# A change to a kernel

A Trainium2 kernel in raw Bass. Each change is traced through the code before it is run; then its result is given, and at the end why.

## The inputs

From the reference program:

~~~python
kernel_name = 'mk_adaln_attn_ffn_d1_seqx_r4_553b1d'
~~~

The reference program's inputs, by name, type and shape:

~~~text
x: float32 [8, 512, 256]
cond_1024: float32 [8, 256]
L0_cond_Wx: float32 [256, 256]
L0_cond_Wh: float32 [256, 256]
L0_cond_b: float32 [256]
L0_attn_A_log: float32 [64]
L0_attn_D: float32 [256]
L0_attn_C_re: float32 [256, 64]
L0_attn_C_im: float32 [256, 64]
L0_attn_log_dt: float32 [256]
L0_cond2_W_f: float32 [256, 256]
L0_cond2_b_f: float32 [256]
L0_cond2_W_i: float32 [256, 256]
L0_cond2_b_i: float32 [256]
L0_cond2_W_h: float32 [256, 256]
L0_cond2_b_h: float32 [256]
L0_ffn_router_w: float32 [256, 16]
L0_ffn_router_b: float32 [16]
L0_ffn_w_gate: float32 [16, 256, 352]
L0_ffn_w_up: float32 [16, 256, 352]
L0_ffn_w_down: float32 [16, 352, 256]
L0_ffn_sw_gate: float32 [256, 352]
L0_ffn_sw_up: float32 [256, 352]
L0_ffn_sw_down: float32 [352, 256]
~~~

## The kernel

This version passes the check below. Parts that the changes do not touch are left out, as marked.

~~~python
from contextlib import ExitStack
import concourse.bass as bass
from concourse import mybir
F32 = mybir.dt.float32
I32 = mybir.dt.int32
BF16 = mybir.dt.bfloat16
F32R = mybir.dt.float32r
ACT = mybir.ActivationFunctionType
ALU = mybir.AluOpType
AX = mybir.AxisListType
P = 128
B, S, D = 8, 512, 256
C = D // P
TB = S // P
R = B * TB
Q = 32
J = P // Q
W = D // J
G = 8
NST = 64
HB = 64
NB = S // HB
RB = B * NB
CP = 8
NCH = P // CP
IT = S // G // 2
KP = P // IT
F = 352
FT = [(0, 128), (128, 128), (256, 96)]
NE, K = 16, 2
CAP = int(-(-1.25 * B * S * K // NE))
CT = CAP // P
HALF = CAP // 2
DX = D + 2
XG = 2 * CT * DX
XGP = -(-XG // 8) * 8
EW = 2 * C * F + 3 * D
N = B * S
PIECES = NE
EPS = 1e-8
WARM = 8
GR = 2 * TB
NGR = R // GR
TURNS = [[(0, t, 6, t) for t in range(4)], [(1, t, 7, t) for t in range(4)], [(c, 4, 6, c) for c in range(2)]]
EARLY = 4
AHEAD = EARLY - 1
def build(nc, x_tok, x_steps, h0_gate, wx_d, wh_d, b_rec_d, pack_d,
          gate_w, gate_b, router_w, router_b, sh_gate, sh_up, sh_down, ex_gate, ex_up, ex_down,
          ident_d, tri_d, resets_d, iota_e_d, out):
    k_pad = nc.dram_tensor("k_pad", [D, 2 * HB], F32).ap()
    slots_in = nc.dram_tensor("slots_in", [NE * CAP, DX], F32).ap()
    with ExitStack() as ctx:
        def sb(name, shape, dt=F32):
            return ctx.enter_context(nc.sbuf_tensor(name, shape, dt))
        def sem(name):
            return ctx.enter_context(nc.semaphore(name))
# ... lines 57 to 61 left out
        h0r, a_bc, a_q, dt_q, c_q, d_k, masks, consts, iota_t, resets_t, rows_to = [pack[:, sum(sizes[:n]):sum(sizes[:n + 1])] for n in range(len(sizes))]
# ... lines 63 to 65 left out
        lam = sb("lam", [P, P])
# ... lines 67 to 81 left out
        wx = shared.enter_context(nc.sbuf_tensor("wx", [P, C, D], F32))
        wh = shared.enter_context(nc.sbuf_tensor("wh", [P, C, D], F32))
        gw = shared.enter_context(nc.sbuf_tensor("gw", [P, 3, C, D], F32))
        big = shared.enter_context(nc.sbuf_tensor("big", [P, R * D], F32))
# ... lines 86 to 88 left out
        tok = shared.enter_context(nc.sbuf_tensor("tok", [P, R * DX], F32))
        u_tok = tok[:, 0:R * D].rearrange("p (c r) -> p c r", r=RB)
        hid_tok = tok[:, :].rearrange("p (r d) -> p r d", d=DX)
        mid = shared.enter_context(nc.sbuf_tensor("mid", [P, R * D], F32))
        x1T = mid[:, :].rearrange("p (c r t) -> p c r t", c=C, t=P)
        blank = mid[:, 0:CT * DX].rearrange("p (t d) -> p t d", t=CT)
        arena = shared.enter_context(nc.sbuf_tensor("arena", [P, 11776], F32))
        def part(at, shape):
            n = 1
            for s in shape:
                n *= s
            v = arena[:, at:at + n]
            if len(shape) == 2:
                return v.rearrange("p (a b) -> p a b", a=shape[0])
            if len(shape) == 3:
                return v.rearrange("p (a b c) -> p a b c", a=shape[0], b=shape[1])
            if len(shape) == 4:
                return v.rearrange("p (a b c d) -> p a b c d", a=shape[0], b=shape[1], c=shape[2])
            return v
        tz = mid[:, :].rearrange("p (c t) -> p c t", t=HB)
        qd = part(0, [P, HB])
        pw = part(8192, [2, CP, NST])
        xc = part(9216, [2, CP, RB])
        hring = part(9216, [2 * G, C, B])
        pair = part(9728, [2, P])
        d0 = part(10240, [2, CP, RB])
# ... lines 115 to 126 left out
        def in_mid(at):
            return mid[:, at:at + 512]
# ... lines 129 to 142 left out
        def place(name, shape, dt=F32R):
            return taken.enter_context(nc.sbuf_tensor(name, shape, dt))
        OLD = 5 * C * D
# ... lines 146 to 176 left out
        GU = 2 * C * F
        def one_back(i, z):
            return i - 1 + z, 1 - z
        def one_on(i, z):
            return i + z, 1 - z
# ... lines 182 to 185 left out
        ps = ctx.enter_context(nc.psum_tensor("ps", [P, 8, 512], F32))
# ... lines 187 to 192 left out
        (s_first, s_const, s_x, s_ps0, s_zero, s_dtm, s_dta, s_lam, s_kq, s_kqe, s_kc, s_qd, s_kmm, s_kev, s_xdone, s_hist,
         s_utr, s_uev, s_uea, s_sz, s_pa, s_pe, s_d0, s_tz, s_tmm, s_xc, s_qmm, s_x1, s_c, s_out,
         s_x1tr, s_x1ev, s_fmm, s_cmm, s_fi, s_sa, s_ic, s_ln, s_dif, s_ex, s_hid, s_htr, s_hev, s_hadd, s_lg, s_z, s_e, s_cnt, s_rank, s_idx, s_wt,
         s_sw, s_swhi, s_swlo, s_gu, s_shhi, s_shlo, s_sahi, s_salo, s_smm, s_ssil, s_sact, s_sdn, s_sacc, s_sc, s_zf,
         s_blank, s_rows, s_dest, s_xtr, s_xhi, s_xev, s_whg, s_wlg, s_whd, s_wld, s_emm, s_esil, s_eact, s_ehi, s_elo, s_edn, s_eev) = [sems[n] for n in names]
        s_xs = [sem("s_xs0"), sem("s_xs1")]
        s_kst = sem("s_kst")
        s_state = sem("s_state")
        s_late = sem("s_late")
        s_ident = sem("s_ident")
        s_slot = sem("s_slot")
        s_pair = sem("s_pair")
        s_sum = [sem("s_sum0"), sem("s_sum1")]
        s_h = [sem("s_h0"), sem("s_h1")]
        s_yst = [sem("s_yst0"), sem("s_yst1")]
        s_ewg = [sem("s_ewg0"), sem("s_ewg1")]
        s_ewd = [sem("s_ewd0"), sem("s_ewd1")]
        s_xg = [sem("s_xg0"), sem("s_xg1")]
        block = ctx.enter_context(nc.Block())
        first = ((wx, wx_d), (brow, b_rec_d))
        late = ((tri, tri_d), (h0g, h0_gate), (gw, gate_w), (gb, gate_b), (rw, router_w), (rb, router_b),
                (resets, resets_d), (iota_e, iota_e_d))
        FIRST_LOADED, LOADED, LATE = 16 * len(first), 16, 16 * len(late)
        NT = 2 * C
        LATER = (2, 3, 5, 7)
        NIN = 3 * (C + 1)
        INPUTS = {1: (0, 1), 2: (1, 3), 3: (3, 4), 4: (4, 6), 5: (6, 7), 6: (7, NIN)}
        def gate_bank(t, q):
            return (2 * t) % 6 + q if q < 2 else 2 + t
        def shared_banks(nf):
            if nf < 3 * AHEAD:
                return ((0, 1), (4, 5), (4, 5))[nf % 3]
            return nf % 2, 2 + nf % 2
        def sums_at(bank, t, o):
            if o == 0:
                at = B * (G // 2 * (t % 2) + t // 2)
                return ps[:, bank, at:at + B]
            return ps[:, LATER[2 * bank + t % 2], B * (t // 2):B * (t // 2) + B]
        def columns(j, o):
            return slice(P * o + Q * j, P * o + Q * j + Q)
        def slot_of(tb):
            return (tb + 1) % NB
        def u_out(copy, bank, b0, columns_of_b):
            n = 4 if bank != 6 else 2
            return copy(u_tok.rearrange("p c (b t) -> p c b t", t=NB)[:, :, b0, columns_of_b], ps[:, bank, 0:n * P].rearrange("p (b c) -> p c b", b=n))
        @block.sync
        def _(sp):
# ... lines 240 to 244 left out
            sp.wait_ge(s_zero, 1)
            sp.dma_start(k_pad[:, 0:HB].rearrange("(c p) t -> p c t", p=P), zero[:, 0:C * HB].rearrange("p (c t) -> p c t", c=C)).then_inc(s_kst, 16)
            sp.wait_ge(s_kst, 16)
            kv = k_pad[:, HB:2 * HB].rearrange("(k i c) t -> k i c t", k=C, c=KP)
            def ahead(i, z):
                sp.wait_ge(s_xdone, 2 * i + z + 1)
                sp.dma_start(xst[:, z], x_steps[bass.ds(2 * i + 2 + z, 1)].rearrange("o p k t b -> (o p) k t b")).then_inc(s_xs[z], 16)
            def kernel_home(i):
                sp.wait_ge(s_kev, i + 1)
                for k in range(C):
                    sp.dma_start(kv[k, bass.ds(i, 1)].rearrange("o c t -> (o c) t"), ksb[KP * k:KP * k + KP]).then_inc(s_kst, 16)
# ... lines 256 to 268 left out
            def toeplitz(m):
                for k in range(C):
                    sp.dma_start(tz[HB * k:HB * k + HB, bass.ds(m * CP, CP)], kt[k][:, bass.ds(m * CP, CP)]).then_inc(s_tz, 16)
            sp.wait_ge(s_zf, 16 * NE)
            with sp.Fori(PIECES + 1, IT) as i:
                ahead(i, 0)
                sp.wait_ge(s_kst, 16 * C * i + 16)
                toeplitz(i - (PIECES + 1))
                ahead(i, 1)
                kernel_home(i)
            sp.wait_ge(s_kst, 16 * C * IT + 16)
            for k in range(C):
                sp.dma_start(tz[HB * k:HB * k + HB, P - CP:P], kt[k][:, P - CP:P]).then_inc(s_tz, 16)
            sp.wait_ge(s_x1, NCH + 2)
            sp.dma_start(swg, sh_gate).then_inc(s_sw, 16)
            sp.dma_start(swu, sh_up).then_inc(s_sw, 16)
            sp.dma_start(swd, sh_down).then_inc(s_sw, 16)
            def gate_up_weights(z, e):
                sp.dma_start(gate_of(ew[:, z]), ex_gate[bass.ds(e, 1)].rearrange("o p c f -> (o p) c f")).then_inc(s_ewg[z], 16)
                sp.dma_start(up_of(ew[:, z]), ex_up[bass.ds(e, 1)].rearrange("o p c f -> (o p) c f")).then_inc(s_ewg[z], 16)
            def down_weights(z, e):
                sp.dma_start(down_of(ew[:, z]), ex_down[bass.ds(e, 1)].rearrange("o p c f -> (o p) c f")).then_inc(s_ewd[z], 16)
            def inputs(z, e):
                sp.dma_start(xg[:, z], slots_in[bass.ds(e * CAP, CAP)].rearrange("(t p) d -> p t d", p=P)).then_inc(s_xg[z], 16)
# ... lines 293 to 296 left out
            def first_sum(b):
                sp.wait_ge(s_sacc, b + 1)
                sp.wait_ge(s_hadd, b + 1)
                sp.dma_start(home[:, TB * b:TB * b + TB], xtok[:, TB * b:TB * b + TB]).then_inc(s_out, 16)
# ... lines 301 to 321 left out
        def _(pool):
# ... lines 323 to 325 left out
            def kernel_args(i):
                d = dta_q[:, bass.ds(KP * i, KP)]
                pool.tensor_tensor(kq, d.unsqueeze(2).to_broadcast([P, KP, HB]), iota_t.unsqueeze(1).to_broadcast([P, KP, HB]), ALU.mult).then_inc(s_kq, 1)
            def power_args(m):
                pool.tensor_tensor(pw[:, m % 2], dt_q[:, CP * m:CP * m + CP].unsqueeze(2).to_broadcast([P, CP, NST]),
                                   a_bc.unsqueeze(1).to_broadcast([P, CP, NST]), ALU.mult).then_inc(s_pa, 1)
            pool.wait_ge(s_const, LOADED)
            pool.wait_ge(s_rows, 1)
            pool.tensor_copy(blank[:, :, D], rows_to[:, R:R + CT]).then_inc(s_blank, 1)
            pool.wait_ge(s_dta, 1)
            kernel_args(0)
            pool.wait_ge(s_dtm, 3)
            for m in range(2):
                power_args(m)
            pool.wait_ge(s_lam, 1)
            for m in range(2):
                pool.tensor_tensor(d0[:, m], lam[:, CP * m:CP * m + CP].unsqueeze(2).to_broadcast([P, CP, RB]),
                                   resets_t.unsqueeze(1).to_broadcast([P, CP, RB]), ALU.mult).then_inc(s_d0, 1)
            zeros = zero[:, 0:C * G * B].rearrange("p (k t b) -> p k t b", k=C, b=B)
            def keep(tb, i, half):
                group = hring[:, G * half:G * half + G][:, ::-1].rearrange("p t k b -> p k t b")
                pool.wait_ge(s_zero, 1)
                pool.wait_ge(s_h[0], 2 * G * i + G * half + G + 1)
                pool.wait_ge(s_h[1], 2 * G * i + G * half + G + 1)
                pool.tensor_tensor(uT[:, slot_of(tb)].rearrange("p b k t -> p k t b")[:, :, bass.ds(i * (-2 * G) + (HB * (tb + 1) - G - G * half), G), :], group, zeros, ALU.add).then_inc(s_hist, 1)
            for tb in range(NB):
                with pool.Fori(IT // NB * tb, IT // NB * (tb + 1)) as i:
                    keep(tb, i, 0)
                    pool.wait_ge(s_zero, 1)
                    pool.wait_ge(s_kmm, i + 1)
                    pool.wait_ge(s_qd, i + 1)
                    kernel_args(i + 1)
                    keep(tb, i, 1)
            for m in range(2, NCH):
                pool.wait_ge(s_zero, 1)
                pool.wait_ge(s_tmm, m - 1)
                power_args(m)
            pool.wait_ge(s_zf, 16 * NE)
            for g in range(NGR):
                rows = slice(GR * g, GR * (g + 1))
                pool.wait_ge(s_hev, 4 * g + 4)
                pool.wait_ge(s_wt, g + 1)
                pool.tensor_copy(hid_tok[:, rows, D], rows_to[:, rows])
                for k in range(K):
                    if k >= 1:
                        pool.wait_ge(s_sc, 16 * GR * (K * g + k))
                    pool.tensor_copy(hid_tok[:, rows, D + 1], wt[:, k, rows]).then_inc(s_rows, 1)
                    pool.wait_ge(s_rows, K * g + k + 2)
                    for r in range(GR * g, GR * (g + 1)):
                        pool.indirect_dma_start(out=slots_in[:, :], out_offset=bass.IndirectOffsetOnAxis(ap=idx[:, k, r:r + 1], axis=0),
                                                in_=hid_tok[:, r, :], in_offset=None, bounds_check=NE * CAP - 1, oob_is_err=False).then_inc(s_sc, 16)
            def rows_of(i, z):
                pool.wait_ge(s_xg[z], 16 * i + 16)
                if i > 0:
                    pool.wait_ge(s_yst[z], 16 * CT * i)
                pool.wait_ge(s_zero, 1)
                pool.tensor_copy(share[:, z], xg[:, z, :, D + 1])
                pool.tensor_copy(dest[:, z], xg[:, z, :, D]).then_inc(s_dest, 1)
            def results_home(i, z):
                pool.wait_ge(s_dest, 2 * i + z + 1)
                if i + z > 0:
                    pool.wait_ge(s_yst[1 - z], 16 * CT * (i + z))
                for t in range(CT):
                    pool.wait_ge(s_eev, 10 * i + 5 * z + t + 1)
                    pool.wait_ge(s_zero, 1)
                    pool.indirect_dma_start(out=out[:, :], out_offset=bass.IndirectOffsetOnAxis(ap=dest[:, z, t:t + 1], axis=0),
                                            in_=yo[:, z, t], in_offset=None, bounds_check=N + CAP - 1, oob_is_err=True, compute_op=ALU.add).then_inc(s_yst[z], 16)
            pool.wait_ge(s_smm, 3 * B)
            pool.wait_ge(s_out, 16 * B)
# ... lines 395 to 400 left out
        def _(pe):
            pe.wait_ge(s_zero, 1)
            zero16 = zero[:].bitcast(BF16)
            def keep_up(columns):
                nc.tensor.matmul(ps[:, 6, 0:columns], zero16[:, 0:P], zero16[:, 0:columns], start=True, stop=True)
            def keep_groups_up(columns):
                for j in range(J):
                    nc.tensor.matmul(ps[Q * j:Q * j + Q, 6, 0:columns], zero16[:, 0:Q], zero16[:, 0:columns], start=True, stop=True, tile_position=(0, Q * j))
            def kernel_sums(half):
                for c in range(KP // 2 * half, KP // 2 * half + KP // 2):
                    last = nc.tensor.matmul(ps[0:C * KP, 4, 0:HB], cblk[:, c], kq[:, c], start=c == 0, stop=c == KP - 1, skip_group_check=True, tile_position=(0, 0))
                if half == 1:
                    last.then_inc(s_kmm, 1)
            def two_turned(i):
                pe.wait_ge(s_pair, i + 1)
                for j in range(2):
                    last = nc.tensor.transpose(ps[:, 6, P * j:P * j + P], pair[:, j], ident[:])
                last.then_inc(s_utr, 1)
# ... lines 419 to 431 left out
            def state_product(bank, t, o, k, groups):
                n = bank * G + t
                for j in groups:
                    last = nc.tensor.matmul(sums_at(bank, t, o)[Q * j:Q * j + Q], wh[:, k, columns(j, o)], hring[:, (n - 1) % (2 * G), k],
                                            start=False, stop=k == C - 1, skip_group_check=True, tile_position=(0, Q * j))
                return last
# ... lines 438 to 445 left out
            def steps(i, bank):
                for t in range(G):
                    n = bank * G + t
                    pe.wait_ge(s_h[0], 2 * G * i + n + 1)
                    state_product(bank, t, 0, 0, range(J))
                    state_product(bank, t, 1, 0, range(J // 2))
                    pe.wait_ge(s_h[1], 2 * G * i + n + 1)
                    state_product(bank, t, 0, 1, range(J)).then_inc(s_sum[0], 1)
                    state_product(bank, t, 1, 0, range(J // 2, J))
                    state_product(bank, t, 1, 1, range(J)).then_inc(s_sum[1], 1)
                    for u in range(*INPUTS.get(t, (0, 0))):
                        if u == 1:
                            pe.wait_ge(s_xs[1 - bank], 16 * i + 16 + 16 * bank)
                        last = inputs_summed(1 - bank, u)
                        if u == NIN - 1:
                            last.then_inc(s_xdone, 1)
                    if n in (0, 2, 10, 12, 14):
                        if n == 10:
                            pe.wait_ge(s_uev, i + 1)
                        keep_groups_up(192)
                    if n == 4:
                        pe.wait_ge(s_ident, 16)
                        two_turned(i)
                    if n == G - 1:
                        pe.wait_ge(s_kqe, i + 1)
                        pe.wait_ge(s_kc, i + 1)
                        kernel_sums(0)
                    if n == G:
                        kernel_sums(1)
            pe.wait_ge(s_state, 16)
            with pe.Fori(0, IT) as i:
                for bank in range(2):
                    steps(i, bank)
            pe.wait_ge(s_hist, 2 * IT + 2)
            pe.wait_ge(s_kev, IT)
            pe.wait_ge(s_late, LATE)
            for bq in range(2):
                for b in range(4):
                    last = nc.tensor.transpose(ps[:, 2 + bq, b * P:(b + 1) * P], uTp[:, 4 * bq + b], ident[:])
                last.then_inc(s_utr, 1)
            def rows_of_half(k):
                return slice(HB * k, HB * k + HB)
            def block_states(m):
                z = m % 2
                pe.wait_ge(s_pe, m + 1)
                if m >= 2:
                    pe.wait_ge(s_xc, m - 1)
                for c in range(CP):
                    for k in range(C):
                        to = ps[rows_of_half(k), z, RB * c:RB * c + RB].rearrange("p (b t) -> p b t", t=NB)[:, :, 1:NB]
                        last = nc.tensor.matmul(to, pw[rows_of_half(k), z, c], u_tok[rows_of_half(k), CP * m + c].rearrange("p (b t) -> p b t", t=NB)[:, :, 0:NB - 1],
                                                start=True, stop=True, skip_group_check=True, tile_position=(HB * k, HB * k))
                last.then_inc(s_tmm, 1)
            def to_tokens(m, c, k, odd):
                return ps[rows_of_half(odd), 2 + 2 * (m % 2) + k, 0:R * CP].rearrange("p (r c) -> p r c", c=CP)[:, :, c]
            def own_block(m):
                if m >= 2:
                    pe.wait_ge(s_x1, m + 1)
                for c in range(CP):
                    for k in range(C):
                        for odd in range(2):
                            nc.tensor.matmul(to_tokens(m, c, k, odd), tz[rows_of_half(k), CP * m + c], u_tok[rows_of_half(k), CP * m + c].rearrange("p (r e) -> p r e", e=2)[:, :, odd],
                                             start=c == 0, stop=False, skip_group_check=True, tile_position=(HB * k, HB * odd))
            def carried(m):
                pe.wait_ge(s_xc, m + 1)
                for c in range(CP):
                    for k in range(C):
                        for odd in range(2):
                            last = nc.tensor.matmul(to_tokens(m, c, k, odd), qd[rows_of_half(k), CP * m + c], xc[rows_of_half(k), m % 2, c].rearrange("p (r e) -> p r e", e=2)[:, :, odd],
                                                    start=False, stop=True, skip_group_check=True, tile_position=(HB * k, HB * odd))
                last.then_inc(s_qmm, 1)
            pe.wait_ge(s_uev, IT + 1)
            pe.wait_ge(s_uea, 1)
            pe.wait_ge(s_sz, 1)
            block_states(0)
            pe.wait_ge(s_tz, 16 * C * NCH)
            pe.wait_ge(s_qd, IT)
            for m in range(NCH):
                if m + 1 < NCH:
                    block_states(m + 1)
                own_block(m)
                carried(m)
            def x1_turned(b):
                for c in range(C):
                    if b == 6:
                        pe.wait_ge(*((s_hev, 3), (s_idx, 1))[c])
                    elif b >= 1:
                        pe.wait_ge(s_x1ev, 2 * (b - 1) + c + 1)
                    for tb in range(TB):
                        last = nc.tensor.transpose(ps[:, 6 + c, tb * P:(tb + 1) * P], xtok[:, 4 * b + tb, c * P:(c + 1) * P], ident[:])
                    last.then_inc(s_x1tr, 1)
# ... lines 537 to 550 left out
            def logits(g):
                if 2 * g + 5 < B:
                    pe.wait_ge(s_x1ev, 2 * (2 * g + 5) + 1)
                else:
                    pe.wait_ge(s_hev, 4 * g - 1)
                pe.wait_ge(s_hid, 4 * g + 4)
                for c in range(C):
                    for j in range(J):
                        last = nc.tensor.matmul(ps[Q * j:Q * j + Q, 6, 0:GR * Q].rearrange("p (r q) -> p r q", q=Q), rw[:, c],
                                                hidT[:, c, GR * g:GR * g + GR, Q * j:Q * j + Q], start=c == 0, stop=c == C - 1,
                                                skip_group_check=True, tile_position=(0, Q * j))
                last.then_inc(s_lg, 1)
            def ranks(g):
                pe.wait_ge(s_cnt, g + 1)
                pe.wait_ge(s_hev, 4 * g + 4)
                for h in range(2):
                    last = nc.tensor.matmul(ps[:, 7, h * GR * NE:(h + 1) * GR * NE], tri[:, h], rt[g][:, 9], start=True, stop=True)
                last.then_inc(s_rank, 1)
            def gate_sum(n, q):
                b, z = n // C, n % C
                for c in range(C):
                    last = nc.tensor.matmul(ps[:, gate_bank(n % NT, q), :], gw[:, q, c, z * P:(z + 1) * P], x1T[:, c, 4 * b:4 * b + 4, :].rearrange("p r t -> p (r t)"), start=c == 0, stop=c == C - 1)
                return last
# ... lines 574 to 589 left out
            def candidate(n):
                t = n % NT
                pe.wait_ge(s_fi, 2 * (n - t) + (4 if t < 2 else 6))
                gate_sum(n, 2).then_inc(s_cmm, 1)
            def shared_gate_up(b, f):
# ... lines 595 to 621 left out
            def inputs_turned(i, z, units):
                pe.wait_ge(s_xg[z], 16 * i + 16)
                for u in units:
                    if u == 2:
                        pe.wait_ge(s_xev, 6 * i + 3 * z + 1)
                    for c, t, bank, at in TURNS[u]:
                        last = nc.tensor.transpose(ps[:, bank, at * P:(at + 1) * P], xg[:, z, t, c * P:(c + 1) * P], ident[:])
                    last.then_inc(s_xtr, 1)
# ... lines 630 to 703 left out
            def down(i, z, first, turn=None):
                pe.wait_ge(s_wld, 2 * i + z + 1)
                for t in range(CT):
                    pe.wait_ge(s_elo, 12 * i + 6 * z + (3 if (t + 1) * P <= HALF else 6))
                    if not (first and t < 2):
                        pe.wait_ge(s_eev, 10 * i + 5 * z + t - 1)
# ... lines 710 to 717 left out
            def expert(i, z, first, second, more):
                if not first:
                    gate_up(i, z, False)
                if more:
                    inputs_turned(*one_on(i, z), (0, 1))
                if first:
                    inputs_turned(*one_on(i, z), (2,))
                else:
                    down(*one_back(i, z), second, one_on(i, z) if more else None)
# ... lines 727 to 748 left out
        def _(act):
# ... lines 750 to 752 left out
            act.wait_ge(s_const, LOADED)
            nc.scalar.activation(a_bc[:], a_bc[:], ACT.Exp).then_inc(s_dtm, 1)
            nc.scalar.activation(a_q[:], a_q[:], ACT.Exp).then_inc(s_dtm, 1)
            nc.scalar.activation(dt_q[:], dt_q[:], ACT.Exp).then_inc(s_dtm, 1)
            act.wait_ge(s_dta, 1)
            nc.scalar.activation(lam[:], dta_q[:, 0:P], ACT.Exp, scale=-float(HB)).then_inc(s_lam, 1)
            def steps(i):
                for n in range(2 * G):
                    if n % G == 0:
                        act.wait_ge(s_hist, 2 * i + n // G + 1)
                    for o in range(C):
                        act.wait_ge(s_sum[o], 2 * G * i + n + 1)
                        nc.scalar.activation(hring[:, n, o], sums_at(n // G, n % G, o), ACT.Tanh).then_inc(s_h[o], 1)
                    if n in (2, 3):
                        if n == 2:
                            act.wait_ge(s_kq, i + 1)
                        half = kq[:, KP // 2 * (n - 2):KP // 2 * (n - 1)]
                        last = nc.scalar.activation(half, half, ACT.Exp)
                        if n == 3:
                            last.then_inc(s_kqe, 1)
            with act.Fori(0, IT) as i:
                steps(i)
            def powers(m):
                act.wait_ge(s_pa, m + 1)
                nc.scalar.activation(pw[:, m % 2], pw[:, m % 2], ACT.Exp, scale=consts[:, 4:5]).then_inc(s_pe, 1)
            def block_decays(m):
                act.wait_ge(s_xc, m - 1)
                for c in range(CP):
                    last = nc.scalar.activation(d0[:, m % 2, c], resets_t, ACT.Copy, scale=lam[:, CP * m + c:CP * m + c + 1])
                last.then_inc(s_d0, 1)
            powers(0)
            act.wait_ge(s_utr, IT + 2)
            u_out(lambda to, v: nc.scalar.activation(to, v, ACT.Copy), 3, slice(4, 8), NB - 1).then_inc(s_uea, 1)
            powers(1)
            act.wait_ge(s_lam, 1)
            for m in range(2, NCH):
                block_decays(m)
                powers(m)
            act.preload_act_table(ACT.Sigmoid)
            def x1_out(b):
                for c in range(C):
                    act.wait_ge(s_zero, 1)
                    act.wait_ge(s_x1tr, 2 * b + c + 1)
                    nc.scalar.activation(x1T[:, c, bass.ds(TB * b, TB), :], ps[:, 6 + c, :].rearrange("p (r t) -> p r t", r=TB), ACT.Copy).then_inc(s_x1ev, 1)
            def gates(n):
                t, z = n % NT, n % C
                act.wait_ge(s_fmm, n + 1)
                if n >= NT:
                    act.wait_ge(s_hid, n - NT + 1)
                for q in range(2):
                    nc.scalar.activation(gbuf[:, t, q], ps[:, gate_bank(t, q), :], ACT.Sigmoid, bias=gb[:, q, z:z + 1]).then_inc(s_fi, 1)
            def logarithms(n):
                t = n % NT
                act.wait_ge(s_sa, n + 1)
                nc.scalar.activation(gbuf[:, t, 0], gbuf[:, t, 0], ACT.Ln, bias=consts[:, 6:7])
                nc.scalar.activation(gbuf[:, t, 2], gbuf[:, t, 2], ACT.Ln, bias=consts[:, 5:6]).then_inc(s_ln, 1)
            def exponentials(n):
                t = n % NT
                act.wait_ge(s_dif, n + 1)
                nc.scalar.activation(gbuf[:, t, 2], gbuf[:, t, 2], ACT.Exp).then_inc(s_ex, 1)
                total = gbuf[:, t, 3, 0:1]
                nc.scalar.activation(gbuf[:, t, 0, 0:S - 1], gbuf[:, t, 3, 1:S], ACT.Exp, scale=-1.0, bias=total)
                nc.scalar.activation(gbuf[:, t, 0, S - 1:S], total, ACT.Exp).then_inc(s_ex, 1)
            def hid_out(b):
                for c in range(C):
                    act.wait_ge(s_zero, 1)
                    act.wait_ge(s_htr, 2 * b + c + 1)
                    nc.scalar.activation(hid_tok[:, bass.ds(TB * b, TB), c * P:(c + 1) * P], ps[:, 6 + c, :].rearrange("p (r d) -> p r d", r=TB), ACT.Copy).then_inc(s_hev, 1)
            def route_exponentials(g):
                act.wait_ge(s_z, g + 1)
                nc.scalar.activation(rt[g][:, 2], rt[g][:, 1], ACT.Exp).then_inc(s_e, 1)
            def gate_up_out(b, f):
                nf, fw = 3 * b + f, FT[f][1]
                act.wait_ge(s_smm, nf + (1 if nf < 3 * AHEAD - 1 else 2))
                gate, up = shared_banks(nf)
                nc.scalar.activation(gate_raw[b][f][0:fw], ps[0:fw, gate, :], ACT.Copy)
                nc.scalar.activation(up_raw[b][f][0:fw], ps[0:fw, up, :], ACT.Copy).then_inc(s_gu, 1)
            act.wait_ge(s_zf, 16 * NE)
            x1_out(0)
# ... lines 832 to 853 left out
            def ahead_silu(nf):
                b, f = nf // 3, nf % 3
                fw = FT[f][1]
                act.wait_ge(s_gu, nf + 1)
                nc.scalar.activation(gate_raw[b][f][0:fw], gate_raw[b][f][0:fw], ACT.Silu).then_inc(s_ssil, 1)
            def shared_silu(nf):
                fw = FT[nf % 3][1]
                act.wait_ge(s_smm, nf + 1)
                if nf >= 3 * EARLY + 2:
                    act.wait_ge(s_salo, nf - 3 * EARLY - 1)
                elif nf >= 3 * AHEAD + 2:
                    act.wait_ge(s_sact, nf - 1)
                nc.scalar.activation(ssil[nf % 2][0:fw], ps[0:fw, shared_banks(nf)[0], :], ACT.Silu).then_inc(s_ssil, 1)
            def gate_up_hi(i, z, part):
                if part == 0:
                    act.wait_ge(s_ewg[z], 32 * i + 32)
                at = (gate_of, up_of)[part]
                last = nc.scalar.activation(at(ew_hi[:, z]), at(ew[:, z]), ACT.Copy)
                if part == 1:
                    last.then_inc(s_whg, 1)
            def down_hi(i, z, wait):
                act.wait_ge(s_ewd[z], 16 * i + 16)
                if wait:
                    act.wait_ge(s_edn, 10 * i + 5 * z - 5)
                nc.scalar.activation(down_of(ew_hi[:, z]), down_of(ew[:, z]), ACT.Copy).then_inc(s_whd, 1)
            def inputs_hi(i, z, units):
                for u in units:
                    act.wait_ge(s_xtr, 6 * i + 3 * z + u + 1)
                    c, t, bank, at = TURNS[u][0]
                    n = len(TURNS[u])
                    if u < 2:
                        ins = nc.scalar.activation(xgT_hi[:, u, 0:n * P], ps[:, bank, 0:n * P], ACT.Copy)
                    else:
                        ins = nc.scalar.activation(xgT_hi[:, :, t * P:(t + 1) * P], ps[:, bank, at * P:(at + n) * P].rearrange("p (c t) -> p c t", c=C), ACT.Copy)
                    ins.then_inc(s_xhi, 1)
            def results_out(i, z, wait, turn=None):
                act.wait_ge(s_dest, 2 * i + z + 1)
                for t in range(CT):
                    act.wait_ge(s_edn, 10 * i + 5 * z + t + 1)
                    if wait and t == 0:
                        act.wait_ge(s_yst[z], 16 * CT * i)
                    nc.scalar.activation(yo[:, z, t], ps[:, 4 + (z + t) % 2, 0:D], ACT.Copy, scale=share[:, z, t:t + 1]).then_inc(s_eev, 1)
                    if turn is not None and t == 2:
                        inputs_hi(*turn, (2,))
            def expert(i, z, first, second, third, more, last=False):
                def product_hi(m):
                    hf, f = m // 3, m % 3
                    fw = FT[f][1]
                    act.wait_ge(s_eact, 12 * i + 6 * z + m + 1)
                    nc.scalar.activation(eact_hi[z][0:fw, f, hf * HALF:(hf + 1) * HALF], eprod[0:fw, m % 2], ACT.Copy).then_inc(s_ehi, 1)
# ... lines 904 to 925 left out
            def shared_hidden_hi(b):
                if b == EARLY:
                    act.wait_ge(s_hid, 2 * B)
                nc.scalar.activation(sh_hi[b % 2][:], hidT[:, :, 4 * b:4 * b + 4, :].rearrange("p c r t -> p c (r t)"), ACT.Copy).then_inc(s_shhi, 1)
            def shared_product_hi(nf):
                b, f = nf // 3, nf % 3
                fw = FT[f][1]
                act.wait_ge(s_sact, nf + 1)
                if f == 0:
                    act.wait_ge(s_sdn, b)
                nc.scalar.activation(sact_hi[0:fw, f], ssil[nf % 2][0:fw], ACT.Copy).then_inc(s_sahi, 1)
            for nf in range(3 * AHEAD):
                ahead_silu(nf)
# ... lines 939 to 944 left out
            act.wait_ge(s_sw, 48)
            nc.scalar.activation(sw_hi[:], sw, ACT.Copy).then_inc(s_swhi, 1)
            shared_hidden_hi(EARLY)
            shared_silu(3 * AHEAD + 2)
# ... lines 949 to 977 left out
        def _(dve):
            chain = [0]
            def link(ins):
                ins.then_inc(s_c, 1)
                chain[0] = chain[0] + 1
                dve.wait_ge(s_c, chain[0])
            nc.vector.memset(ones, 1.0)
            nc.vector.memset(ps[:, 0:5], 0.0).then_inc(s_ps0, 1)
            nc.vector.memset(xc[:, 1, CP // 2:], 0.0).then_inc(s_hist, 2)
            dve.wait_ge(s_const, LOADED)
            for k in range(C):
                nc.vector.tensor_copy(hring[:, 2 * G - 1, k], h0r[:, k]).then_inc(s_h[k], 1)
            nc.vector.memset(spare[:, G * B:2 * G * B], 0.0).then_inc(s_x1, 2)
            dve.wait_ge(s_dtm, 3)
            nc.vector.tensor_tensor(dta_q[:], dt_q, a_q.to_broadcast([P, P + KP]), ALU.mult).then_inc(s_dta, 1)
            def kernel_states(i):
                c = c_q[:, bass.ds(KP * i, KP)]
                nc.vector.tensor_tensor(cblk, c.unsqueeze(2).to_broadcast([P, KP, C * KP]), masks, ALU.mult).then_inc(s_kc, 1)
            def decays_out(i):
                dve.wait_ge(s_kqe, i + 1)
                c = c_q[:, bass.ds(KP * i, KP)]
                nc.vector.tensor_tensor(qd[:, bass.ds(KP * i, KP)], kq, c.unsqueeze(2).to_broadcast([P, KP, HB]), ALU.mult).then_inc(s_qd, 1)
            def kernel_out(i):
                dve.wait_ge(s_kmm, i + 1)
                dve.wait_ge(s_kst, 16 * C * i + 16)
                rows = slice(0, C * KP)
                nc.vector.tensor_scalar(ksb[rows, 1:HB], ps[rows, 4, 1:HB], 1.0, None, ALU.mult)
                nc.vector.tensor_tensor(ksb[rows, 0:1], ps[rows, 4, 0:1], d_k[rows, bass.ds(i, 1)], ALU.add).then_inc(s_kev, 1)
            def copied(to, v):
                return nc.vector.tensor_copy(to, v)
            dve.wait_ge(s_slot, 1)
            for tb in range(NB):
                with dve.Fori(IT // NB * tb, IT // NB * (tb + 1)) as i:
                    dve.wait_ge(s_hist, 2 * i + 2)
                    nc.vector.tensor_copy(pair, uTp[:, bass.ds(2 * i, 2)]).then_inc(s_pair, 1)
                    kernel_states(i)
                    decays_out(i)
                    dve.wait_ge(s_utr, i + 1)
                    u_out(copied, 6, bass.ds(2 * i - 2 * (IT // NB) * tb, 2), max(tb, 1) - 1).then_inc(s_uev, 1)
                    kernel_out(i)
            for o in range(C):
                dve.wait_ge(s_h[o], S + 1)
            nc.vector.memset(ps[:, 0:2].rearrange("p n (c t) -> p (n c) t", t=NB)[:, :, 0], 0.0).then_inc(s_sz, 1)
            dve.wait_ge(s_utr, IT + 1)
            u_out(copied, 2, slice(0, 4), NB - 1).then_inc(s_uev, 1)
            def carry(m):
                dve.wait_ge(s_tmm, m + 1)
                dve.wait_ge(s_d0, m + 1)
                if m >= 2:
                    dve.wait_ge(s_qmm, m - 1)
                z = m % 2
                nc.vector.tensor_tensor_scan(xc[:, z].rearrange("p c r -> p (c r)"), d0[:, z].rearrange("p c r -> p (c r)"), ps[:, z, :], 0.0, ALU.mult, ALU.add).then_inc(s_xc, 1)
            def add_x(m):
                dve.wait_ge(s_qmm, m + 1)
                at = 2 + 2 * (m % 2)
                xv = xtok[:].rearrange("p r (k c) -> p k r c", k=C)[:, :, :, CP * m:CP * m + CP]
                nc.vector.tensor_tensor(xv, ps[:, at:at + 2, 0:R * CP].rearrange("p k (r c) -> p k r c", c=CP), xv, ALU.add).then_inc(s_x1, 1)
            dve.wait_ge(s_x, 16 * PIECES)
            for m in range(NCH + 1):
# ... lines 1037 to 1041 left out
            def gate_sums(n):
                t = n % NT
                dve.wait_ge(s_fi, 2 * n + 2)
                link(nc.vector.tensor_tensor(gbuf[:, t, 2], gbuf[:, t, 0], gbuf[:, t, 1], ALU.add))
                nc.vector.scalar_tensor_tensor(gbuf[:, t, 0], gbuf[:, t, 2], EPS, gbuf[:, t, 0], ALU.mult, ALU.add).then_inc(s_sa, 1)
            def input_parts(n):
                t, z = n % NT, n % C
                dve.wait_ge(s_cmm, n + 1)
                nc.vector.scalar_tensor_tensor(gbuf[:, t, 1], ps[:, gate_bank(t, 2), :], gb[:, 2, z:z + 1], gbuf[:, t, 1], ALU.add, ALU.mult).then_inc(s_ic, 1)
            def log_sums(n):
                t = n % NT
                v = lambda m: gbuf[:, t, m]
                dve.wait_ge(s_ln, n + 1)
                link(nc.vector.tensor_tensor_scan(v(3)[:, ::-1], v(0)[:, ::-1], v(2)[:, ::-1], 0.0, ALU.add, ALU.subtract))
                nc.vector.tensor_tensor(v(2), v(3), v(2), ALU.subtract).then_inc(s_dif, 1)
            def hidden(n):
                t, b, z = n % NT, n // C, n % C
                v = lambda m: gbuf[:, t, m]
                dve.wait_ge(s_ex, 2 * n + 1)
                dve.wait_ge(s_ic, n + 1)
                link(nc.vector.tensor_tensor(v(2), v(1), v(2), ALU.mult))
                link(nc.vector.tensor_tensor_scan(v(2), v(2), zeros, 0.0, ALU.add, ALU.add))
                dve.wait_ge(s_ex, 2 * n + 2)
                nc.vector.scalar_tensor_tensor(hidT[:, z, 4 * b:4 * b + 4, :].rearrange("p r t -> p (r t)"), v(0), h0g[:, z, b:b + 1], v(2), ALU.mult, ALU.add).then_inc(s_hid, 1)
            def route_logits(g):
                v = lambda m: rt[g][:, m].rearrange("p (r e) -> p r e", e=NE)
                dve.wait_ge(s_lg, g + 1)
                turned = rt[g][:, 10:12].rearrange("p m n -> p (m n)")
                link(nc.vector.transpose(turned, ps[:, 6, 0:GR * Q]))
                link(nc.vector.tensor_tensor(v(0), turned.rearrange("p (r e) -> p r e", e=Q)[:, :, 0:NE], rb[:].unsqueeze(1).to_broadcast([P, GR, NE]), ALU.add))
                link(nc.vector.tensor_reduce(sm[g][:, 0], v(0), AX.X, ALU.max))
                nc.vector.tensor_tensor(v(1), v(0), sm[g][:, 0].unsqueeze(2).to_broadcast([P, GR, NE]), ALU.subtract).then_inc(s_z, 1)
            def route_choice(g):
                v = lambda m: rt[g][:, m].rearrange("p (r e) -> p r e", e=NE)
# ... lines 1076 to 1115 left out
            def ahead_products(b):
                for f, (f0, fw) in enumerate(FT):
                    dve.wait_ge(s_ssil, 3 * b + f + 1)
                    nc.vector.tensor_tensor(sact3[b][0:fw, f], gate_raw[b][f][0:fw], up_raw[b][f][0:fw], ALU.mult).then_inc(s_sact, 1)
            def shared_product(nf):
                f, fw = nf % 3, FT[nf % 3][1]
                to = ssil[nf % 2][0:fw] if nf >= 3 * EARLY else sact3[AHEAD][0:fw, f]
                dve.wait_ge(s_ssil, nf + 1)
                nc.vector.tensor_tensor(to, ssil[nf % 2][0:fw], ps[0:fw, shared_banks(nf)[1], :], ALU.mult).then_inc(s_sact, 1)
            def shared_sum(b):
                dve.wait_ge(s_sdn, b + 1)
                if b >= EARLY:
                    dve.wait_ge(s_hadd, b + 1)
                for q in range(2):
                    last = nc.vector.tensor_tensor(xtok[:, 4 * b + 2 * q:4 * b + 2 * q + 2, :], ps[:, 4 + q, :].rearrange("p (r d) -> p r d", r=2), xtok[:, 4 * b + 2 * q:4 * b + 2 * q + 2, :], ALU.add)
                last.then_inc(s_sacc, 1)
            def shared_hidden_lo(b):
                dve.wait_ge(s_shhi, b - EARLY + 1)
                nc.vector.tensor_tensor(sh_lo[b % 2][:], hidT[:, :, 4 * b:4 * b + 4, :].rearrange("p c r t -> p c (r t)"), sh_hi[b % 2][:].bitcast(F32), ALU.subtract).then_inc(s_shlo, 1)
            def add_hidden(b):
                if b < EARLY:
                    dve.wait_ge(s_sacc, b + 1)
                dve.wait_ge(s_hev, 2 * b + 2)
                rows = slice(TB * b, TB * (b + 1))
                nc.vector.tensor_tensor(xtok[:, rows], xtok[:, rows], hid_tok[:, rows, 0:D], ALU.add).then_inc(s_hadd, 1)
# ... lines 1141 to 1162 left out
            def shared_product_lo(nf):
                f, fw = nf % 3, FT[nf % 3][1]
                dve.wait_ge(s_sahi, nf - 3 * EARLY + 1)
                nc.vector.tensor_tensor(sact_lo[0:fw, f], ssil[nf % 2][0:fw], sact_hi[0:fw, f].bitcast(F32), ALU.subtract).then_inc(s_salo, 1)
# ... lines 1167 to 1184 left out
            def gate_up_lo(i, z, part):
                if part == 0:
                    dve.wait_ge(s_whg, 2 * i + z + 1)
                at = (gate_of, up_of)[part]
                last = nc.vector.tensor_tensor(at(ew_lo[z]), at(ew[:, z]), at(ew_hi[:, z]).bitcast(F32), ALU.subtract)
                if part == 1:
                    last.then_inc(s_wlg, 1)
            def down_lo(i, z):
                dve.wait_ge(s_whd, 2 * i + z + 1)
                nc.vector.tensor_tensor(down_of(ew_lo[z]), down_of(ew[:, z]), down_of(ew_hi[:, z]).bitcast(F32), ALU.subtract).then_inc(s_wld, 1)
            def inputs_lo(i, z, units):
                for u in units:
                    tiles = TURNS[u]
                    dve.wait_ge(s_xhi, 6 * i + 3 * z + u + 1)
                    c, t, bank, at = tiles[0]
                    n = len(tiles)
                    if u < 2:
                        ins = nc.vector.tensor_tensor(xgT_lo[:, u, 0:n * P], ps[:, bank, 0:n * P], xgT_hi[:, u, 0:n * P].bitcast(F32), ALU.subtract)
                    else:
                        ins = nc.vector.tensor_tensor(xgT_lo[:, :, t * P:(t + 1) * P], ps[:, bank, at * P:(at + n) * P].rearrange("p (c t) -> p c t", c=C),
                                                      xgT_hi[:, :, t * P:(t + 1) * P].bitcast(F32), ALU.subtract)
                    ins.then_inc(s_xev, 1)
            def expert(i, z, first, more, last=False):
                def product_lo(m):
                    hf, f = m // 3, m % 3
                    fw = FT[f][1]
                    dve.wait_ge(s_ehi, 12 * i + 6 * z + m + 1)
                    at = slice(hf * HALF, (hf + 1) * HALF)
                    nc.vector.tensor_tensor(eact_lo[z][0:fw, f, at], eprod[0:fw, m % 2], eact_hi[z][0:fw, f, at].bitcast(F32), ALU.subtract).then_inc(s_elo, 1)
# ... lines 1214 to 1260 left out
def kernel(x, cond_1024, L0_cond_Wx, L0_cond_Wh, L0_cond_b, L0_attn_A_log, L0_attn_D, L0_attn_C_re, L0_attn_C_im,
# ... lines 1262 to 1268 left out
    def rows(w):
        return np.asarray(w).reshape(C, P, -1).transpose(1, 0, 2)
    def down(w):
        w = np.asarray(w)
        w = np.concatenate([w, np.zeros((3 * P - F, D), f32)])
        return w.reshape(3, P, D).transpose(1, 0, 2)
# ... lines 1275 to 1284 left out
    consts = np.zeros((P, 8), f32)
# ... lines 1286 to 1292 left out
    pack = (rows(cond.T), np.broadcast_to(a_log, (P, NST)), np.tile(a_log, C), np.concatenate([np.repeat(dt.reshape(C, P), HB, 0), over], 1),
# ... lines 1294 to 1321 left out
    args = [nc.dram_tensor(n, a.shape, mybir.dt.from_np(a.dtype), kind="ExternalInput").ap() for n, a in arrays.items()]
    out = nc.dram_tensor("out", [N + CAP, D], F32, kind="ExternalOutput").ap()
# ... lines 1324 to 1327 left out
~~~

## The check

Each version is built for the chip and then run in the instruction-level simulator with its race detector on. The run must end, and the outputs must be finite and agree with the reference within bounds. A version can fail by a data race, a semaphore race, a deadlock, NaN or inf, wrong values, a read of memory that it has not written, or a refusal by the build. The simulator fills memory that was never written with NaN and refuses most reads of bytes that still belong to an earlier tile.

## Change 1, to the kernel above

~~~diff
--- before.py
+++ after.py
@@ -199,6 +199,7 @@
         s_kst = sem("s_kst")
         s_state = sem("s_state")
         s_late = sem("s_late")
+        s_own = sem("s_own")
         s_ident = sem("s_ident")
         s_slot = sem("s_slot")
         s_pair = sem("s_pair")
@@ -216,6 +217,7 @@
         NT = 2 * C
         LATER = (2, 3, 5, 7)
         NIN = 3 * (C + 1)
+        SLOTS = 3
         INPUTS = {1: (0, 1), 2: (1, 3), 3: (3, 4), 4: (4, 6), 5: (6, 7), 6: (7, NIN)}
         def gate_bank(t, q):
             return (2 * t) % 6 + q if q < 2 else 2 + t
@@ -279,6 +281,10 @@
             sp.wait_ge(s_kst, 16 * C * IT + 16)
             for k in range(C):
                 sp.dma_start(tz[HB * k:HB * k + HB, P - CP:P], kt[k][:, P - CP:P]).then_inc(s_tz, 16)
+            sp.wait_ge(s_tz, 16 * C * NCH)
+            for m in range(2, NCH):
+                sp.wait_ge(s_own, m - 1)
+                sp.dma_start(tz[:, CP * (m % 2):CP * (m % 2) + CP], tz[:, CP * m:CP * m + CP]).then_inc(s_tz, 16)
             sp.wait_ge(s_x1, NCH + 2)
             sp.dma_start(swg, sh_gate).then_inc(s_sw, 16)
             sp.dma_start(swu, sh_up).then_inc(s_sw, 16)
@@ -337,10 +343,12 @@
             pool.wait_ge(s_dtm, 3)
             for m in range(2):
                 power_args(m)
+            def block_decays(m):
+                pool.tensor_tensor(d0[:, m % 2], lam[:, CP * m:CP * m + CP].unsqueeze(2).to_broadcast([P, CP, RB]),
+                                   resets_t.unsqueeze(1).to_broadcast([P, CP, RB]), ALU.mult).then_inc(s_d0, 1)
             pool.wait_ge(s_lam, 1)
             for m in range(2):
-                pool.tensor_tensor(d0[:, m], lam[:, CP * m:CP * m + CP].unsqueeze(2).to_broadcast([P, CP, RB]),
-                                   resets_t.unsqueeze(1).to_broadcast([P, CP, RB]), ALU.mult).then_inc(s_d0, 1)
+                block_decays(m)
             zeros = zero[:, 0:C * G * B].rearrange("p (k t b) -> p k t b", k=C, b=B)
             def keep(tb, i, half):
                 group = hring[:, G * half:G * half + G][:, ::-1].rearrange("p t k b -> p k t b")
@@ -360,6 +368,8 @@
                 pool.wait_ge(s_zero, 1)
                 pool.wait_ge(s_tmm, m - 1)
                 power_args(m)
+                pool.wait_ge(s_xc, m)
+                block_decays(m)
             pool.wait_ge(s_zf, 16 * NE)
             for g in range(NGR):
                 rows = slice(GR * g, GR * (g + 1))
@@ -485,46 +495,54 @@
                 last.then_inc(s_utr, 1)
             def rows_of_half(k):
                 return slice(HB * k, HB * k + HB)
-            def block_states(m):
-                z = m % 2
-                pe.wait_ge(s_pe, m + 1)
-                if m >= 2:
-                    pe.wait_ge(s_xc, m - 1)
+            def block_states(z):
                 for c in range(CP):
                     for k in range(C):
                         to = ps[rows_of_half(k), z, RB * c:RB * c + RB].rearrange("p (b t) -> p b t", t=NB)[:, :, 1:NB]
-                        last = nc.tensor.matmul(to, pw[rows_of_half(k), z, c], u_tok[rows_of_half(k), CP * m + c].rearrange("p (b t) -> p b t", t=NB)[:, :, 0:NB - 1],
+                        last = nc.tensor.matmul(to, pw[rows_of_half(k), z, c], u_tok[rows_of_half(k), CP * z + c].rearrange("p (b t) -> p b t", t=NB)[:, :, 0:NB - 1],
                                                 start=True, stop=True, skip_group_check=True, tile_position=(HB * k, HB * k))
                 last.then_inc(s_tmm, 1)
-            def to_tokens(m, c, k, odd):
-                return ps[rows_of_half(odd), 2 + 2 * (m % 2) + k, 0:R * CP].rearrange("p (r c) -> p r c", c=CP)[:, :, c]
-            def own_block(m):
-                if m >= 2:
-                    pe.wait_ge(s_x1, m + 1)
+            def to_tokens(z, c, k, odd):
+                return ps[rows_of_half(odd), 2 + 2 * z + k, 0:R * CP].rearrange("p (r c) -> p r c", c=CP)[:, :, c]
+            def own_block(z):
                 for c in range(CP):
                     for k in range(C):
                         for odd in range(2):
-                            nc.tensor.matmul(to_tokens(m, c, k, odd), tz[rows_of_half(k), CP * m + c], u_tok[rows_of_half(k), CP * m + c].rearrange("p (r e) -> p r e", e=2)[:, :, odd],
-                                             start=c == 0, stop=False, skip_group_check=True, tile_position=(HB * k, HB * odd))
-            def carried(m):
-                pe.wait_ge(s_xc, m + 1)
+                            last = nc.tensor.matmul(to_tokens(z, c, k, odd), tz[rows_of_half(k), CP * z + c], u_tok[rows_of_half(k), CP * z + c].rearrange("p (r e) -> p r e", e=2)[:, :, odd],
+                                                    start=c == 0, stop=False, skip_group_check=True, tile_position=(HB * k, HB * odd))
+                last.then_inc(s_own, 1)
+            def carried(z):
                 for c in range(CP):
                     for k in range(C):
                         for odd in range(2):
-                            last = nc.tensor.matmul(to_tokens(m, c, k, odd), qd[rows_of_half(k), CP * m + c], xc[rows_of_half(k), m % 2, c].rearrange("p (r e) -> p r e", e=2)[:, :, odd],
+                            last = nc.tensor.matmul(to_tokens(z, c, k, odd), qd[rows_of_half(k), CP * z + c], xc[rows_of_half(k), z, c].rearrange("p (r e) -> p r e", e=2)[:, :, odd],
                                                     start=False, stop=True, skip_group_check=True, tile_position=(HB * k, HB * odd))
                 last.then_inc(s_qmm, 1)
+            def stand():
+                nc.tensor.matmul(ps[0:Q, 6, 0:B], zero16[:, 0:Q], zero16[:, 0:B], start=True, stop=True, tile_position=(0, 0))
             pe.wait_ge(s_uev, IT + 1)
-            pe.wait_ge(s_uea, 1)
-            pe.wait_ge(s_sz, 1)
+            pe.wait_ge(s_uea, SLOTS)
+            pe.wait_ge(s_xc, 1)
+            pe.wait_ge(s_pe, 1)
             block_states(0)
             pe.wait_ge(s_tz, 16 * C * NCH)
             pe.wait_ge(s_qd, IT)
-            for m in range(NCH):
-                if m + 1 < NCH:
-                    block_states(m + 1)
-                own_block(m)
-                carried(m)
+            with pe.Fori(0, NCH // 2) as i:
+                for z in range(2):
+                    m = 2 * i + z
+                    pe.wait_ge(s_x1, m + 1)
+                    pe.wait_ge(s_tz, 16 * m + 16 * (C * NCH - 1))
+                    stand()
+                    own_block(z)
+                    pe.wait_ge(s_pe, m + 2)
+                    pe.wait_ge(s_xc, m + 1)
+                    pe.wait_ge(s_uea, 2 * m + SLOTS - 1)
+                    stand()
+                    block_states(1 - z)
+                    pe.wait_ge(s_xc, m + 2)
+                    pe.wait_ge(s_uea, 2 * m + SLOTS - 2)
+                    stand()
+                    carried(z)
             def x1_turned(b):
                 for c in range(C):
                     if b == 6:
@@ -774,20 +792,25 @@
                 steps(i)
             def powers(m):
                 act.wait_ge(s_pa, m + 1)
-                nc.scalar.activation(pw[:, m % 2], pw[:, m % 2], ACT.Exp, scale=consts[:, 4:5]).then_inc(s_pe, 1)
-            def block_decays(m):
-                act.wait_ge(s_xc, m - 1)
-                for c in range(CP):
-                    last = nc.scalar.activation(d0[:, m % 2, c], resets_t, ACT.Copy, scale=lam[:, CP * m + c:CP * m + c + 1])
-                last.then_inc(s_d0, 1)
+                nc.scalar.activation(pw[:, m % 2], pw[:, m % 2], ACT.Exp, scale=consts[:, 4:5]).then_inc(s_pe, 2 if m == NCH - 1 else 1)
+            def steps_to_slot(m):
+                act.wait_ge(s_own, m - 1)
+                to = CP * (m % 2)
+                nc.scalar.activation(u_tok[:, to:to + CP], u_tok[:, CP * m:CP * m + CP], ACT.Copy).then_inc(s_uea, 1)
+            def decays_to_slot(m):
+                act.wait_ge(s_qmm, m - 1)
+                to = CP * (m % 2)
+                nc.scalar.activation(qd[:, to:to + CP], qd[:, CP * m:CP * m + CP], ACT.Copy).then_inc(s_uea, 2 if m == NCH - 1 else 1)
             powers(0)
             act.wait_ge(s_utr, IT + 2)
-            u_out(lambda to, v: nc.scalar.activation(to, v, ACT.Copy), 3, slice(4, 8), NB - 1).then_inc(s_uea, 1)
+            u_out(lambda to, v: nc.scalar.activation(to, v, ACT.Copy), 3, slice(4, 8), NB - 1).then_inc(s_uea, SLOTS)
             powers(1)
-            act.wait_ge(s_lam, 1)
+            act.wait_ge(s_uev, IT + 1)
+            act.wait_ge(s_qd, IT)
             for m in range(2, NCH):
-                block_decays(m)
                 powers(m)
+                steps_to_slot(m)
+                decays_to_slot(m)
             act.preload_act_table(ACT.Sigmoid)
             def x1_out(b):
                 for c in range(C):
@@ -1017,7 +1040,7 @@
                     kernel_out(i)
             for o in range(C):
                 dve.wait_ge(s_h[o], S + 1)
-            nc.vector.memset(ps[:, 0:2].rearrange("p n (c t) -> p (n c) t", t=NB)[:, :, 0], 0.0).then_inc(s_sz, 1)
+            nc.vector.memset(ps[:, 0:2].rearrange("p n (c t) -> p (n c) t", t=NB)[:, :, 0], 0.0).then_inc(s_xc, 1)
             dve.wait_ge(s_utr, IT + 1)
             u_out(copied, 2, slice(0, 4), NB - 1).then_inc(s_uev, 1)
             def carry(m):
~~~

### Trace

1. The diff, in order.
 - New semaphore `s_own` and constant `SLOTS = 3`.
 - SP: after 512 on `s_tz`, fourteen DMAs copy `tz` chunk m into chunk `m % 2`, each adding 16 to `s_tz`.
 - Pool: `block_decays` writes all of `d0`, m = 2..15 included, behind `s_xc`.
 - PE: the chunk loop becomes a `Fori` of eight trips over two slots. It gains `stand()` on bank 6, an extra trailing `block_states`, and new waits on `s_tz`, `s_uea`, `s_xc`, `s_pe`.
 - ACT: loses the decays and gains copies of `u_tok` and `qd` into slots. `s_uea` and `s_pe` counts change.
 - DVE: the memset of banks 0 and 1 signals `s_xc` instead of `s_sz`.

2. Old total of `s_tz`. `sp.Fori(PIECES + 1, IT)` is i = 17..31, 15 trips of two DMAs, plus one pair after: 32 × 16 = 512 = `16 * C * NCH`. SP and PE both wait for 512, which is everything issued by then, so the sources of the copies are complete.

3. SP copies. For m = 2, SP waits `s_own` >= 1 and copies columns 16..23 to 0..7. For m = 3 it waits 2 and copies 24..31 to 8..15. For m = 15 it waits 14 and copies 120..127 to 8..15. Could a copy overwrite a slot still being read? `own_block(m-2)` raises `s_own` to m-1 on its last matmul, and the Trainium skill's TensorE page says matmuls complete in program order. `carried` and `block_states` do not read `tz`. The write-after-read is closed.

4. PE's wait for these copies is `pe.wait_ge(s_tz, 16 * m + 16 * (C * NCH - 1))`: 496 at m = 0, 512 at m = 1, 528 at m = 2, 544 at m = 3, 736 at m = 15. The final total is 512 + 14 × 16 = 736, so the last value is reachable. The first two are already satisfied. The 528 is meant to prove that the m = 2 copy has landed.

5. Can another increment supply the 528? Issue of copy 3 needs only `s_own` >= 2, raised by `own_block(1)`. At m = 1 PE asks for `s_x1` >= 2 (the initial memset gives 2) and `s_tz` >= 512 (already there). Nothing on PE before `own_block(1)` waits for copy 2. Between the two copies SP executes only `sp.wait_ge(s_own, m - 1)`; it does not wait on `s_tz`. Copies 2 and 3 can therefore be in flight together, each adding 16 to `s_tz`.

6. Does one queue order them? The Trainium skill's DMA page says completion is not FIFO per issuing engine, and that two in-flight DMAs sharing a semaphore can let the earlier one's wait pass on the later one's increments. PE reaches the wait for 528 after `own_block(1)`, `block_states(2)` and `carried(1)`, so copy 3 may already have been issued. Its early engine completions can fill the count to 528 while part of slot 0 still holds chunk 0 or is being written. `own_block(2)` would then read `tz[:, 0:8]` unordered with copy 2. At 544 for m = 3, copy 4 (needing `s_own` 3) may be in flight in the same way. The suspicion does not close.

7. Does another wait on PE at m = 2 imply copy 2? `s_x1` >= 3 comes from `add_x(0)`, which depends on `s_qmm` 1. `s_uea` comes from ACT copies of `u_tok` and `qd`. Neither descends from SP's copy. The neighbouring code keeps separate counters per slot, as in `s_xs[z]`, `s_xg[z]`, `s_ewg[z]`; here one counter serves both slots.

8. ACT counts. `u_out` gives `s_uea` 3; steps for m bring it to 2m, decays for m to 2m + 1, and decays 15 to 32. `block_states(m+1)` waits 2m + 2, which is 2(m+1): 2 at m = 0 and 4 at m = 1, right. At m = 15 it waits 32, met by the double increment. `carried` waits 2m + 1, at most 31. All come from one in-order engine.

9. ACT overwrites. `steps_to_slot(m)` waits `s_own` m-1; `block_states(m-2)` precedes `own_block(m-2)` on PE, so both readers of that `u_tok` slot are finished. `decays_to_slot(m)` waits `s_qmm` m-1, meaning `carried(m-2)` is finished. Its source is covered by `s_qd` IT and the DVE part of `u_tok` by `s_uev` IT + 1. ACT's own earlier `u_out` is covered because `s_own` 1 follows PE's wait for `s_uea` 3. Closed.

10. `s_xc` shifts by one: the memset gives 1 and scan m gives m + 2. `block_states(m+1)` waits m + 1, so scan m-1 has left its bank. `carried(m)` waits m + 2, its own scan. Pool's `block_decays(m)` waits m, which is scan m-2. `s_d0` is now raised in order by Pool alone, and `s_lam` was waited before. Counts agree.

11. `s_pe`: powers 15 raises it to 17, and PE's last wait is 17. The extra `block_states(0)` at m = 15 reads `pw`, `u_tok` slot 0 and writes bank 0 after scan 14 (`s_xc` >= 16). DVE reads bank 1 for scan 15, so no bank is shared. `stand()` writes bank 6 on 32 partitions after `s_uev` IT + 1, so DVE's reads of it are over.

12. Deadlock check. `own_block(0)` releases steps 2, `block_states(0)` releases power arguments 2, and `carried(0)` releases decays 2. At m = 1, `block_states(2)` needs `s_pe` 3, `s_xc` 2 and `s_uea` 4, all obtainable from those. SP's later wait on `s_x1` has no reader inside the loop. No cycle is found.

13. Weighing. Everything except `s_tz` closes. The wait for 528 can be met by either of two overlapping copies, a fault in the ordering present from m = 2 whatever the final values. The unordered read of `tz` is its consequence, so the first failure forecast is a semaphore race, with a data race as the next likeliest label. Values may come out right on a schedule where the copies finish in order.

Verdict before the run: it fails with a semaphore race (chance of passing: 14 in 100).

### Result

The version failed with a semaphore race.

~~~text
SemaphoreRace: PE (I-2082) waits for semaphore $123 s_tz >= 528, which can be met by SP (I-213) (incremented it to 528) and also by SP (I-215) (incremented it to 544): on hardware the wait may pass after either.
~~~

## Trying a fix

Steps 5 and 6 found it: I-213 and I-215 are SP's copies for m = 2 and m = 3, and the 528 is PE's wait at m = 2. SP must see each copy land before issuing the next, which leaves all counts unchanged.

~~~diff
--- before.py
+++ after.py
@@ -282,6 +282,6 @@
             for k in range(C):
                 sp.dma_start(tz[HB * k:HB * k + HB, P - CP:P], kt[k][:, P - CP:P]).then_inc(s_tz, 16)
-            sp.wait_ge(s_tz, 16 * C * NCH)
             for m in range(2, NCH):
+                sp.wait_ge(s_tz, 16 * (C * NCH + m - 2))
                 sp.wait_ge(s_own, m - 1)
                 sp.dma_start(tz[:, CP * (m % 2):CP * (m % 2) + CP], tz[:, CP * m:CP * m + CP]).then_inc(s_tz, 16)
~~~

SP now waits 512 before copy 2, 528 before copy 3 and 720 before copy 15. The increment to 544 is therefore ordered after the one to 528 that PE counts, and likewise at every later chunk. The final 736 stands, and SP waits only for its own issued copies, so no cycle is added. The remaining risk is a second fault hidden in the slots, the trailing `block_states` or left-out lines; the printed counts agree. Chance of passing: 85 in 100.

The patched version passed the check.

The run confirms that with the added SP waits the check passes; it was not run on a chip. The patch cures the fault but adds more order than needed. "SP must see each copy land before issuing the next" is too strong: by the printed code a counter for each slot would also do, because copy m + 2 waits on `s_own` for `own_block(m)`, which follows PE's wait for copy m. Given up is the overlap of adjacent copies, such as copies 2 and 3, which write different slots. The fourteen copies and the `Fori` stay.

## Why change 1 failed

An increment that a wait did not count is safe when it is ordered after the wait or after the increments that the wait counted; copy 3's was neither. Before the change, `tz` columns were not reused in the loop: one wait for all 512 covered every DMA on `s_tz`. The Trainium skill's DMA page reports stale reads when in-flight DMAs share a semaphore, so a chip could read old `tz` columns (not run).

The trace in hindsight. The forecast was right. Steps 5 and 6 decided it, and the message confirms them.

The recount agrees: `s_tz` ends at 512 + 14 × 16 = 736, `s_uea` at 32, `s_pe` at 17, and the last `block_states` waits for `s_xc` 16, which is scan 14. The unordered `tz` read in step 6 is a consequence of the same fault, and the patched version orders it. Its pass in the simulator agrees with the closing of steps 8 to 12. Steps 7 and 10 to 12 take it that the DVE loop `for m in range(NCH + 1):`, whose body is left out, calls `carry` and `add_x` in order; the patch does not touch that loop.

To carry over. When several DMAs are counted on one semaphore, check whether a later one can be issued before the consumer's wait for an earlier one has passed; if so, and if nothing orders its increment after the increments that the wait counts, the count does not identify which DMA landed.
